# A change to a kernel

A Trainium2 kernel in raw Bass. Each change is traced through the code before it is run; then its result is given, and at the end why.

## The inputs

From the reference program:

~~~python
kernel_name = 'mk_macaron_d2_jaxref_r8_5d2359'
~~~

The reference program's inputs, by name, type and shape:

~~~text
L0_attn_hidden_states: float32 [4, 1024, 128]
L0_attn_W_in: float32 [512, 128]
L0_attn_conv_w1: float32 [256, 4]
L0_attn_conv_b1: float32 [256]
L0_attn_conv_w2: float32 [256, 4]
L0_attn_conv_b2: float32 [256]
L0_attn_conv_gates: float32 [2]
L0_attn_W_x: float32 [96, 256]
L0_attn_W_dt: float32 [256, 64]
L0_attn_b_dt: float32 [256]
L0_attn_A_log: float32 [256, 16]
L0_attn_D_param: float32 [256]
L0_attn_W_out: float32 [128, 256]
L0_ffn_W_r: float32 [128, 128]
L0_ffn_W_k: float32 [128, 128]
L0_ffn_W_v: float32 [128, 128]
L0_ffn_mu_r: float32 [128]
L0_ffn_mu_k: float32 [128]
L1_attn_gamma: float32 [128]
L1_attn_w_qkv: float32 [3072, 128]
L1_attn_w_out: float32 [128, 1024]
L1_ffn_router_w: float32 [8, 128]
L1_ffn_w1: float32 [8, 512, 128]
L1_ffn_b1: float32 [8, 512]
L1_ffn_w2: float32 [8, 128, 512]
L1_ffn_b2: float32 [8, 128]
~~~

## The kernel

This version passes the check below. Parts that the changes do not touch are left out, as marked.

~~~python
from contextlib import ExitStack
import numpy as np
# ... lines 3 to 8 stand in the diff
ALU = mybir.AluOpType
ACT = mybir.ActivationFunctionType
AX = mybir.AxisListType
P = 128
B, L, D = 4, 1024, 128
NT = B * L // P
TB = L // P
CH = 512
HALVES = L // CH
HALO = 6
LN_EPS = 1e-5
NB = 2
NS = 16
R = 64
BC = 2 * NS
KW = 4
H, DH = 8, 128
E, F = 8, 512
FC = F // P
MT = 72
XSLOTS = 8
YSLOTS = 4
assert MT % XSLOTS == 0 and MT >= 2 * NT + E - 1
class Scope:
    def __init__(self, nc, tag):
        self.nc, self.tag, self.stack, self.sems = nc, tag, ExitStack(), []
    def __enter__(self):
        return self
    def __exit__(self, *e):
        self.stack.__exit__(*e)
        if e[0] is None and self.sems:
            self.nc.clear_and_free_semaphores(self.sems)
            self.nc.all_engine_barrier()
    def sb(self, name, shape, dt=F32):
        return self.stack.enter_context(self.nc.sbuf_tensor(f"{self.tag}_{name}", shape, dt))
    def ps(self, name, shape, dt=F32):
        return self.stack.enter_context(self.nc.psum_tensor(f"{self.tag}_{name}", shape, dt))
    def sem(self, name):
        handle = self.nc.alloc_semaphore(f"{self.tag}_{name}")
        self.sems.append(handle)
        return handle
    def block(self):
        return self.stack.enter_context(self.nc.Block())
def load_phase(nc, g, A):
    with Scope(nc, "load") as s:
# ... lines 54 to 57 left out
        block = s.block()
        @block.sync
        def _(sp):
# ... lines 61 to 66 left out
        def _(act):
            for dst, name in g.weights:
                act.dma_start(dst, A[name]).then_inc(g.loaded, 16)
        @block.gpsimd
        def _(pool):
            pool.memset(g.ident[:, :], 0.0).then_inc(ident_zero, 1)
# ... lines 73 to 76 left out
        def _(dve):
            dve.memset(g.xnT[:, :, 0:HALO], 0.0).then_inc(halo_zero, 1)
def layernorm_phase(nc, g, tag, keep_tokens=False, rms_gamma=None):
    with Scope(nc, tag) as s:
# ... lines 81 to 91 left out
        waited = s.sem("waited")
# ... lines 93 to 99 left out
        block = s.block()
        @block.vector
        def _(dve):
# ... lines 103 to 106 left out
            dve.wait_ge(stats_done, B)
            dve.tensor_tensor(diff, stats[:, :, 1], stats[:, :, 4], ALU.subtract).then_inc(chain, 1)
            dve.tensor_tensor(total, stats[:, :, 1], stats[:, :, 4], ALU.add).then_inc(chain, 1)
            dve.tensor_tensor(m2, stats[:, :, 2], stats[:, :, 5], ALU.add).then_inc(chain, 1)
            dve.wait_ge(chain, 3)
            dve.tensor_tensor(diff, diff, diff, ALU.mult).then_inc(chain, 1)
            dve.tensor_scalar(mean, total, 0.5, None, ALU.mult).then_inc(chain, 1)
            dve.tensor_scalar(m2, m2, 1.0 / D, LN_EPS, ALU.mult, ALU.add).then_inc(chain, 1)
# ... lines 115 to 118 left out
            dve.reciprocal(rstd, std).then_inc(chain, 1)
            dve.wait_ge(chain, 7)
            if rms_gamma is not None:
# ... lines 122 to 124 left out
                dve.tensor_scalar(lengths, lengths, 1e-12, float(D) ** -0.5, ALU.max, ALU.mult).then_inc(chain, 1)
                dve.wait_ge(chain, 8)
                dve.reciprocal(total, lengths).then_inc(chain, 1)
                dve.wait_ge(chain, 9)
                dve.tensor_tensor(rstd, rstd, total, ALU.mult).then_inc(chain, 1)
# ... lines 130 to 141 left out
        def _(pe):
# ... lines 143 to 149 left out
        def _(act):
            act.sem_inc(psT_free, HALVES)
            act.wait_ge(var_ready, 1)
            act.activation(std, var, ACT.Sqrt).then_inc(std_ready, 1)
            if rms_gamma is not None:
                act.wait_ge(shift_ready, 1)
                with act.Fori(0, B) as b:
                    act.wait_ge(lengths_ready, b)
                    act.sem_inc(waited, 1)
                    for j in range(TB):
                        t = bass.ds(b * TB + j, 1)
                        last = act.activation(square[:, j, :], g.x[:, b * TB + j, :], ACT.Square,
                                              bias=shift[:, t], scale=rstd[:, t], accum_out=lengths[:, t])
                    last.then_inc(lengths_ready, 1)
                act.wait_ge(lengths_ready, B)
                act.activation(lengths, lengths, ACT.Sqrt).then_inc(roots_ready, 1)
            with act.Fori(0, B) as b:
                for h in range(HALVES):
                    act.wait_ge(transposed, HALVES * b + h + 1)
                    act.sem_inc(waited, 1)
                    out = g.xnT[:, b, HALO + h * CH:HALO + (h + 1) * CH]
                    if rms_gamma is None:
                        act.activation(out, psT[:, h, :], ACT.Copy).then_inc(psT_free, 1)
                    else:
                        act.activation(out, psT[:, h, :], ACT.Identity, scale=rms_gamma).then_inc(psT_free, 1)
        if keep_tokens:
            @block.sync
            def _(sp):
                for h in range(HALVES):
                    sp.sem_inc(rows_kept[h], 16)
# ... lines 180 to 184 left out
                for h in range(HALVES):
                    sp.wait_ge(rows_kept[h], 16 * (B + 1))
def ffn_phase(nc, g, tag):
    with Scope(nc, tag) as s:
# ... lines 189 to 198 left out
        ps_t = s.ps("ps_t", [P, HALVES, CH])
        consts = s.sem("consts")
        waited = s.sem("waited")
# ... lines 202 to 208 left out
        v_ready = s.sem("v_ready")
        prod_ready = s.sem("prod_ready")
        back = s.sem("back")
        added = s.sem("added")
        block = s.block()
        @block.scalar
        def _(act):
            act.wait_ge(g.loaded, g.LOADED)
            with act.Fori(0, B) as b:
                for h in range(HALVES):
                    for k in range(2):
                        act.wait_ge(mix_ready, 4 * b + 2 * h + k + 1)
                        act.sem_inc(waited, 1)
                        act.activation(part[:, k, :], g.xnT[:, b, HALO + h * CH:HALO + (h + 1) * CH], ACT.Identity,
                                       scale=mu[:, k:k + 1]).then_inc(part_ready, 1)
# ... lines 224 to 231 left out
        def _(pe):
            pe.wait_ge(g.loaded, g.LOADED)
            with pe.Fori(0, B) as b:
                for h in range(HALVES):
                    pe.wait_ge(added, HALVES * b)
# ... lines 237 to 240 left out
                for h in range(HALVES):
                    pe.wait_ge(square_ready, HALVES * b + h + 1)
                    pe.matmul(ps_v[:, h, :], w[:, 2, :], relu[:, h, :], start=True, stop=True).then_inc(v_ready, 1)
# ... lines 244 to 249 left out
        def _(dve):
            dve.wait_ge(g.loaded, g.LOADED)
            dve.tensor_scalar(one_minus[:, :], mu[:, :], -1.0, 1.0, ALU.mult, ALU.add).then_inc(consts, 1)
            dve.wait_ge(consts, 1)
            dve.sem_inc(mix_ready, 2)
            with dve.Fori(0, B) as b:
                for h in range(HALVES):
                    for k in range(2):
                        dve.wait_ge(part_ready, 4 * b + 2 * h + k + 1)
                        lo = HALO - 1 + h * CH
                        dve.scalar_tensor_tensor(out=mixed[:, h, k, :], in0=g.xnT[:, b, lo:lo + CH],
                                                 scalar=one_minus[:, k:k + 1], in1=part[:, k, :],
                                                 op0=ALU.mult, op1=ALU.add).then_inc(mix_ready, 1)
                for h in range(HALVES):
                    dve.wait_ge(gate_ready, HALVES * b + h + 1)
                    dve.wait_ge(v_ready, HALVES * b + h + 1)
                    dve.tensor_tensor(prod[:, h, :], gate[:, h, :], ps_v[:, h, :], ALU.mult).then_inc(prod_ready, 1)
                for h in range(HALVES):
                    dve.wait_ge(back, HALVES * b + h + 1)
                    x = g.x[:, bass.ds(b * TB + h * 4, 4), :]
                    dve.scalar_tensor_tensor(out=x, in0=ps_t[:, h, :].rearrange("p (j c) -> p j c", j=4), scalar=0.5,
                                             in1=x, op0=ALU.mult, op1=ALU.add).then_inc(added, 1)
def mamba_phase(nc, g, A):
    with Scope(nc, "mamba") as s:
# ... lines 274 to 302 left out
        bank = s.ps("bank", [P, 8, CH])
# ... lines 304 to 321 left out
        v_ready = s.sem("v_ready")
# ... lines 323 to 338 left out
        y_ready = s.sem("y_ready")
        projected = s.sem("projected")
        added = s.sem("added")
        block = s.block()
# ... lines 343 to 347 left out
        def _(pool):
            pool.memset(xin[:, :, 0:HALO], 0.0).then_inc(pick_steps, 1)
# ... lines 350 to 355 left out
            pool.sem_inc(read_ready, 4)
# ... lines 357 to 371 left out
        def _(act):
            act.wait_ge(g.loaded, g.LOADED)
            act.activation(gates[:, :], g.gates[:, :], ACT.Exp, accum_out=gsum[:, :]).then_inc(gate_exp, 1)
            act.activation(neg_a[:, :, :], g.a_log[:, :, :], ACT.Exp).then_inc(gate_exp, 1)
            with act.Fori(0, B) as b:
                for h in range(HALVES):
# ... lines 378 to 381 left out
                    for blk in range(NB):
                        for k in range(2):
                            act.wait_ge(conv_ready, 8 * b + 4 * h + 2 * blk + k + 1)
                            act.wait_ge(xc_ready, HALVES * b + h)
                            act.activation((silu1, silu2)[k][:, blk, :], bank[:, 2 + 2 * blk + k, :], ACT.Silu,
                                           bias=g.conv_b[:, blk, k:k + 1]).then_inc(silu_ready, 1)
                    for blk in range(NB):
                        act.wait_ge(z_ready, 4 * b + NB * h + blk + 1)
                        act.wait_ge(y_ready, NB * b)
                        act.activation(zs[:, blk, cols(h)], bank[:, 6 + blk, :], ACT.Silu).then_inc(zs_ready, 1)
                    act.wait_ge(low_ready, HALVES * b + h + 1)
                    act.activation(low[:, :], bank[0:R, 0, :], ACT.Copy).then_inc(low_copied, 1)
                    act.activation(bc_hi[:, :], bank[0:3 * BC, 1, :], ACT.Copy).then_inc(bc_split, 1)
                    act.activation(bc[0:BC, cols(h)], bank[0:BC, 1, :], ACT.Copy).then_inc(bc_split, 1)
                    act.wait_ge(bc_rest_ready, HALVES * b + h + 1)
                    act.activation(bc_mid[2 * BC:3 * BC, :], bc_rest[2 * BC:3 * BC, :], ACT.Copy).then_inc(bc_split, 1)
                    act.activation(bc[BC:2 * BC, cols(h)], bc_rest[BC:2 * BC, :], ACT.Copy).then_inc(bc_split, 1)
                    for blk in range(NB):
                        act.wait_ge(dt_ready, 4 * b + NB * h + blk + 1)
                        act.activation(v[:, blk, :], bank[:, 2 + blk, :], ACT.Identity, bias=g.b_dt[:, blk:blk + 1])\
                            .then_inc(v_ready, 1)
                    act.wait_ge(v_ready, 4 * b + NB * h + NB)
# ... lines 404 to 406 left out
                    act.activation(ex[:, :, :], mag[:, :, :], ACT.Exp, scale=-1.0).then_inc(ex_ready, 1)
                    act.wait_ge(ex_ready, HALVES * b + h + 1)
                    act.activation(ln[:, :, :], ex[:, :, :], ACT.Ln, bias=1.0).then_inc(ln_ready, 1)
# ... lines 410 to 421 left out
        def _(dve):
            dve.wait_ge(gate_exp, 2)
            dve.reciprocal(gsum[:, :], gsum[:, :]).then_inc(consts, 1)
            dve.tensor_scalar(g.neg_a[:, :, :], neg_a[:, :, :], -1.0, None, ALU.mult).then_inc(consts_done, 1)
# ... lines 426 to 430 left out
            dve.tensor_scalar(gates[:, :], gates[:, :], gsum[:, :], None, ALU.mult).then_inc(consts, 1)
            dve.wait_ge(consts, 2)
            dve.sem_inc(scanned, NB)
            with dve.Fori(0, B) as b:
                for h in range(HALVES):
# ... lines 436 to 440 left out
                    dve.scalar_tensor_tensor(out=xc[:, :, cols(h)], in0=silu2[:, :, :], scalar=gates[:, 1:2],
                                             in1=xc[:, :, cols(h)], op0=ALU.mult, op1=ALU.add).then_inc(xc_ready, 1)
                    dve.wait_ge(bc_split, 8 * b + 4 * h + 1)
                    dve.tensor_tensor(bc_rest[BC:2 * BC, :], bank[BC:2 * BC, 1, :], bc_hi[BC:2 * BC, :], ALU.subtract)
                    dve.tensor_tensor(bc_rest[2 * BC:3 * BC, :], bank[2 * BC:3 * BC, 1, :], bc_hi[2 * BC:3 * BC, :],
                                      ALU.subtract).then_inc(bc_rest_ready, 1)
                    dve.wait_ge(bc_split, 8 * b + 4 * h + 4)
                    dve.tensor_tensor(bc[2 * BC:3 * BC, cols(h)], bc_rest[2 * BC:3 * BC, :], bc_mid[2 * BC:3 * BC, :],
                                      ALU.subtract).then_inc(bc_ready, 1)
# ... lines 450 to 465 left out
                for n in range(NS):
                    for blk in range(NB):
                        dve.wait_ge(b_spread, NS * b + n + 1)
                        dve.wait_ge(scanned, NB * NS * b + NB * n + blk + 1)
                        dve.tensor_tensor(drive[:, blk, :], u[:, blk, :],
                                          bank[:, 0:2, :].rearrange("p k t -> p (k t)"), ALU.mult).then_inc(driven, 1)
                    for blk in range(NB):
# ... lines 473 to 476 left out
                        dve.tensor_tensor_scan(state[:, blk, :], decay[:, blk, :], drive[:, blk, :], 0.0,
                                               ALU.mult, ALU.add).then_inc(scanned, 1)
                for blk in range(NB):
                    dve.wait_ge(summed, NB * NS * b + NB * NS + NB)
                    dve.wait_ge(projected, b)
                    dve.scalar_tensor_tensor(out=y[:, blk, :], in0=xc[:, blk, :], scalar=g.d_param[:, blk:blk + 1],
                                             in1=bank[:, 4 + 2 * blk:6 + 2 * blk, :].rearrange("p k t -> p (k t)"),
                                             op0=ALU.mult, op1=ALU.add).then_inc(y_part, 1)
                for blk in range(NB):
                    dve.wait_ge(y_part, NB * b + blk + 1)
                    dve.wait_ge(zs_ready, 4 * b + 4)
                    dve.tensor_tensor(y[:, blk, :], y[:, blk, :], zs[:, blk, :], ALU.mult).then_inc(y_ready, 1)
                dve.wait_ge(projected, b + 1)
                xb = g.x[:, bass.ds(b * TB, TB), :]
                dve.tensor_tensor(xb, xb, bank[:, 0:2, :].rearrange("p k (j c) -> p (k j) c", c=D), ALU.add)\
                    .then_inc(added, 1)
        @block.tensor
        def _(pe):
            pe.wait_ge(consts_done, 1 + NB * 2 * KW)
            pe.wait_ge(pick_steps, 5)
            pe.sem_inc(summed, NB)
            with pe.Fori(0, B) as b:
                for h in range(HALVES):
                    pe.wait_ge(added, b)
# ... lines 501 to 509 left out
                    pe.wait_ge(v_ready, 4 * b + NB * h)
                    pe.wait_ge(silu_ready, 8 * b + 4 * h)
                    pe.wait_ge(c_copied, NS * b)
                    for blk in range(NB):
                        pe.wait_ge(x_copied, 2 * NB * b + NB * h + blk + 1)
                        for k in range(2):
                            for tap in range(KW):
                                at = HALO + h * CH - (k + 1) * (KW - 1 - tap)
# ... lines 518 to 535 left out
                pe.wait_ge(v_ready, 4 * b + 4)
# ... lines 537 to 556 left out
                pe.wait_ge(y_ready, NB * b + NB)
# ... lines 558 to 563 left out
        def _(sp):
            sp.wait_ge(added, B)
def load_experts_phase(nc, g, A):
    with Scope(nc, "fetch") as s:
        block = s.block()
        @block.sync
        def _(sp):
            for dst, name in g.late_weights:
                sp.dma_start(dst, A[name]).then_inc(g.late_loaded, 16)
def moe_route_phase(nc, g, tag):
    with Scope(nc, tag) as s:
# ... lines 575 to 579 left out
        first, second, both = field("first"), field("second"), field("both")
# ... lines 581 to 585 left out
        before = s.sb("before", [P, P], BF16)
# ... lines 587 to 622 left out
        block = s.block()
# ... lines 624 to 628 left out
        def _(pool):
# ... lines 630 to 641 left out
            pool.memset(before[:, :], 1.0).then_inc(before_zero, 1)
# ... lines 643 to 646 left out
        def _(pe):
            pe.wait_ge(g.late_loaded, g.LATE_LOADED)
            for t in range(NT):
                lo = HALO + (t % TB) * P
# ... lines 651 to 658 left out
            for T in range(2 * NT):
                if T % GROUP == 0:
                    pe.wait_ge(lists_ready, T // GROUP + 1)
# ... lines 662 to 665 left out
        def _(act):
            act.wait_ge(shifted, 1)
            act.activation(score[:, :, :], prob[:, :, :], ACT.Exp).then_inc(exp_ready, 1)
        @block.vector
        def _(dve):
# ... lines 671 to 678 left out
            dve.tensor_tensor(prob[:, :, :], logits, spread(top), ALU.subtract).then_inc(shifted, 1)
# ... lines 680 to 699 left out
            dve.tensor_tensor(g.weight[:, 0, :], p1[:, :], denom[:, :], ALU.mult).then_inc(rows_ready, 1)
            dve.tensor_tensor(g.weight[:, 1, :], p2[:, :], denom[:, :], ALU.mult).then_inc(rows_ready, 1)
# ... lines 702 to 747 left out
            dve.tensor_scalar(none[:, :], found[:, :], 0.0, float(4 * B * L), ALU.is_lt, ALU.mult).then_inc(chain, 1)
# ... lines 749 to 751 left out
            dve.tensor_tensor(found[:, :], found[:, :], none[:, :], ALU.add).then_inc(chain, 1)
# ... lines 753 to 757 left out
def moe_expert_phase(nc, g, tag):
    with Scope(nc, tag) as s:
        xs = s.sb("xs", [P, XSLOTS, D])
# ... lines 761 to 766 left out
        ps_t = s.ps("ps_t", [P, 2, CH])
# ... lines 768 to 776 left out
        y_ready = s.sem("y_ready")
        y_out = [s.sem(f"y_out{k}") for k in range(YSLOTS)]
        block = s.block()
# ... lines 780 to 790 left out
        def _(pool):
# ... lines 792 to 800 left out
            for n in range(MT):
                if n + XSLOTS - 2 < MT:
                    gather(n + XSLOTS - 2)
                pool.wait_ge(y_ready, n + 1)
# ... lines 805 to 811 left out
        def _(pe):
            def step(n, r, known):
                if on(known, 0):
# ... lines 815 to 818 left out
                    pe.transpose(ps_x[:, r % 2, 0:P], xs[:, k, :], g.ident[:, :]).then_inc(x_turned, 1)
# ... lines 820 to 833 left out
                if on(known, 3):
# ... lines 835 to 837 left out
                    pe.wait_ge(y_ready, n - 3 + 1 - 2 if known is None else max(known - 4, 0))
# ... lines 839 to 844 left out
        def _(act):
            act.sem_inc(xT_ready, 2)
            act.sem_inc(hT_ready, 2)
            def step(n, r, known):
                if on(known, 0):
# ... lines 850 to 852 left out
                    act.activation(xT[:, r % 2, :], ps_x[:, r % 2, 0:P], ACT.Copy).then_inc(xT_ready, 1)
# ... lines 854 to 861 left out
        def _(dve):
            dve.sem_inc(pre_ready, 2)
            def step(n, r, known):
# ... lines 865 to 872 left out
                if on(known, 3):
# ... lines 874 to 881 left out
                    dve.tensor_tensor(ys[:, k, :], ps_y[:, m_of(r), 0:D], g.b2[:, bass.ds(e * D, D)], ALU.add)\
                        .then_inc(y_ready, 1)
# ... lines 884 to 886 left out
def moe_combine_phase(nc, g, tag):
    with Scope(nc, tag) as s:
        GROUP = 4
        rows = s.sb("rows", [P, 2, NT, D])
        fetched = [s.sem(f"fetched{q}") for q in range(NT // GROUP)]
        half_added = s.sem("half_added")
        block = s.block()
        @block.sync
        def _(sp):
            src = g.expert_rows.rearrange("(k t p) c -> p k t c", p=P, t=NT)
            for q in range(NT // GROUP):
                some = slice(q * GROUP, (q + 1) * GROUP)
                for k in range(2):
                    sp.dma_start(rows[:, k, some, :], src[:, k, some, :]).then_inc(fetched[q], 16)
        @block.vector
        def _(dve):
            for q in range(NT // GROUP):
                dve.wait_ge(fetched[q], 16 * 2)
                for k in range(2):
                    for t in range(q * GROUP, (q + 1) * GROUP):
                        if k == 1:
                            dve.wait_ge(half_added, t + 1)
                        last = dve.scalar_tensor_tensor(out=g.x[:, t, :], in0=rows[:, k, t, :],
                                                        scalar=g.weight[:, k, t:t + 1], in1=g.x[:, t, :],
                                                        op0=ALU.mult, op1=ALU.add)
# ... lines 912 to 963 stand in the diff
            pool.memset(causal[:, :], 0.0).then_inc(mask_steps, 1)
            pool.wait_ge(mask_steps, 2)
            pool.affine_select(out=ident16[:, :], in_=ident16[:, :], compare_op=ALU.not_equal, fill=1.0,
# ... lines 967 to 1111 stand in the diff
        block = s.block()
        @block.sync
        def _(sp):
            view = out.rearrange("b (n p) c -> p (b n) c", p=P)
            for q in range(4):
                n = NT // 4
                sp.dma_start(view[:, q * n:(q + 1) * n, :], g.x[:, q * n:(q + 1) * n, :]).then_inc(stored, 16)
            sp.wait_ge(stored, 64)
class Shared:
    pass
STAGES = 6
SKIP = 0
def program(nc, A, out):
    _ = 0
    with ExitStack() as stack:
        g = Shared()
        g.x = stack.enter_context(nc.sbuf_tensor("x", [P, NT, D], F32))
        g.xnT = stack.enter_context(nc.sbuf_tensor("xnT", [P, B, HALO + L], F32))
        g.ident = stack.enter_context(nc.sbuf_tensor("ident", [P, P], F32))
        g.w_ffn = stack.enter_context(nc.sbuf_tensor("w_ffn", [P, 3, D], F32))
        g.mu = stack.enter_context(nc.sbuf_tensor("mu", [P, 2], F32))
        g.w_in = stack.enter_context(nc.sbuf_tensor("w_in", [P, 2 * NB * P], F32))
        g.w_x = stack.enter_context(nc.sbuf_tensor("w_x", [P, NB, R + 3 * BC], F32))
        g.w_dt = stack.enter_context(nc.sbuf_tensor("w_dt", [R, NB * P], F32))
        g.w_out = stack.enter_context(nc.sbuf_tensor("w_out", [P, NB, D], F32))
        g.conv_w = stack.enter_context(nc.sbuf_tensor("conv_w", [P, NB, 2 * KW], F32))
        g.conv_b = stack.enter_context(nc.sbuf_tensor("conv_b", [P, NB, 2], F32))
        g.b_dt = stack.enter_context(nc.sbuf_tensor("b_dt", [P, NB], F32))
        g.d_param = stack.enter_context(nc.sbuf_tensor("d_param", [P, NB], F32))
        g.a_log = stack.enter_context(nc.sbuf_tensor("a_log", [P, NB, NS], F32))
        g.neg_a = stack.enter_context(nc.sbuf_tensor("neg_a", [P, NB, NS], F32))
        g.gates = stack.enter_context(nc.sbuf_tensor("gates", [P, 2], F32))
# ... lines 1144 to 1147 left out
        g.loaded = stack.enter_context(nc.semaphore("loaded"))
        g.LOADED = 16 * len(g.weights)
        g.token_rows = nc.dram_tensor("token_rows", (B * L, D), F32, kind="Internal").ap()
        g.expert_rows = nc.dram_tensor("expert_rows", (2 * B * L, D), F32, kind="Internal").ap()
        load_phase(nc, g, A)
        if STAGES >= 1:
            layernorm_phase(nc, g, "ln0")
            ffn_phase(nc, g, "ffn0")
        if STAGES >= 2 and not SKIP:
            layernorm_phase(nc, g, "ln1")
            mamba_phase(nc, g, A)
        if STAGES >= 3:
            layernorm_phase(nc, g, "ln2")
            g.w1 = stack.enter_context(nc.sbuf_tensor("w1", [P, E * F], F32))
            g.w2 = stack.enter_context(nc.sbuf_tensor("w2", [P, E * F], F32))
            g.b1 = stack.enter_context(nc.sbuf_tensor("b1", [P, E * F], F32))
            g.b2 = stack.enter_context(nc.sbuf_tensor("b2", [P, E * D], F32))
            g.router = stack.enter_context(nc.sbuf_tensor("router", [P, E], F32))
            g.source = stack.enter_context(nc.sbuf_tensor("source", [P, MT], U32))
# ... lines 1167 to 1178 stand in the diff
            ffn_phase(nc, g, "ffn1")
        if STAGES >= 4:
            layernorm_phase(nc, g, "ln3", keep_tokens=True)
            moe_route_phase(nc, g, "route0")
            moe_expert_phase(nc, g, "experts0")
            moe_combine_phase(nc, g, "combine0")
        if STAGES >= 5:
            layernorm_phase(nc, g, "ln4", rms_gamma=g.gamma[:, 0:1])
            attention_phase(nc, g, A)
        if STAGES >= 6:
            layernorm_phase(nc, g, "ln5", keep_tokens=True)
            moe_route_phase(nc, g, "route1")
            moe_expert_phase(nc, g, "experts1")
            moe_combine_phase(nc, g, "combine1")
        store_phase(nc, g, out)
def laid_out(i):
    def t(a):
        return np.ascontiguousarray(np.asarray(a).T)
    def blocks(a):
        a = np.asarray(a)
        return np.ascontiguousarray(a.reshape(NB, P, -1).transpose(1, 0, 2))
    w_x = np.asarray(i["L0_attn_W_x"]).T
    return {
        "hidden": np.ascontiguousarray(np.asarray(i["L0_attn_hidden_states"]).reshape(B * L, D)),
        "w_ffn": np.stack([t(i["L0_ffn_W_r"]), t(i["L0_ffn_W_k"]), t(i["L0_ffn_W_v"])], axis=1),
        "mu": np.stack([np.asarray(i["L0_ffn_mu_r"]), np.asarray(i["L0_ffn_mu_k"])], axis=1),
        "w_in": t(i["L0_attn_W_in"]),
        "w_x": blocks(np.concatenate([w_x[:, :R]] + 3 * [w_x[:, R:]], axis=1)),
        "w_dt": t(i["L0_attn_W_dt"]),
        "w_out": blocks(t(i["L0_attn_W_out"])),
        "conv_w": blocks(np.concatenate([i["L0_attn_conv_w1"], i["L0_attn_conv_w2"]], axis=1)),
        "conv_b": blocks(np.stack([i["L0_attn_conv_b1"], i["L0_attn_conv_b2"]], axis=1)),
        "b_dt": blocks(i["L0_attn_b_dt"])[:, :, 0],
        "d_param": blocks(i["L0_attn_D_param"])[:, :, 0],
        "a_log": blocks(i["L0_attn_A_log"]),
        "w1": np.asarray(i["L1_ffn_w1"]).transpose(2, 0, 1).reshape(P, E * F),
# ... lines 1215 to 1221 stand in the diff
        "gates": np.broadcast_to(np.asarray(i["L0_attn_conv_gates"])[None], (P, 2)),
    }
def kernel(**inputs):
    import concourse.bacc as bacc
    from concourse.bass_utils import run_bass_kernel_spmd
    nc = bacc.Bacc("TRN2", target_bir_lowering=False, num_devices=1)
    arrays, aps = {}, {}
    for name, a in laid_out(inputs).items():
        a = np.ascontiguousarray(a)
        arrays[f"in_{name}"] = a
        aps[name] = nc.dram_tensor(f"in_{name}", a.shape, mybir.dt.from_np(a.dtype), kind="ExternalInput").ap()
    out = nc.dram_tensor("out_x", (B, L, D), F32, kind="ExternalOutput").ap()
    program(nc, aps, out)
    r = run_bass_kernel_spmd(nc, [arrays], core_ids=[0])
    return r.results[0]["out_x"]
~~~

## The check

Each version is built for the chip and then run in the instruction-level simulator with its race detector on. The run must end, and the outputs must be finite and agree with the reference within bounds. A version can fail by a data race, a semaphore race, a deadlock, NaN or inf, wrong values, a read of memory that it has not written, or a refusal by the build. The simulator fills memory that was never written with NaN and refuses most reads of bytes that still belong to an earlier tile. The race detector takes semaphore waits and drains, with what follows from them, as order. Queue order serves between TensorE's matmuls and transposes, except in the row-tile case below; on another engine it does not order a compute instruction's write after an earlier compute instruction's read, whatever the distance. It also counts as data races, when nothing orders them, two engines on one PSUM bank and 32-partition quadrant, reads included; two matmuls from different row tiles of one tiling mode into one bank and quadrant; and two Pool instructions in which different Q7 cores both read or both write the same 16 partitions, the cores being counted from each operand's start partition. A wait on an engine's compute instruction covers its earlier compute instructions. Most reads of SBUF or PSUM bytes last written under another tensor's name are refused, padding included.

## Change 1, to the kernel above

~~~diff
--- before.py
+++ after.py
@@ -3,6 +3,7 @@
 import concourse.bass as bass
 from concourse import mybir
 F32 = mybir.dt.float32
+F32R = mybir.dt.float32r
 BF16 = mybir.dt.bfloat16
 I32 = mybir.dt.int32
 U32 = mybir.dt.uint32
@@ -912,52 +913,61 @@
                         if k == 0:
                             last.then_inc(half_added, 1)
 def attention_phase(nc, g, A):
-    order = [("Q", 0), ("T", 0), ("S", 2), ("Q", 1), ("T", 1), ("S", 3), ("Q", 2), ("T", 2), ("S", 4), ("Q", 3),
-             ("T", 3), ("S", 5), ("PV", 0), ("T", 4), ("S", 6), ("PR", 0), ("T", 5), ("S", 7), ("Q", 4), ("T", 6),
-             ("Q", 5), ("T", 7), ("S", TB), ("PV", 1), ("S", TB + 1), ("PR", 1)]
-    parts = [[(lo, min(lo + 4, i + 1)) for lo in range(0, i + 1, 4)] for i in range(TB)]
-    upto = [sum(len(p) for p in parts[:i + 1]) for i in range(TB)]
-    NQ, NG = 6, TB // 4
-    with Scope(nc, "attn") as s:
-        xs = s.sb("xs", [P, L])
-        w = s.sb("w", [P, 2, 3 * DH])
-        q = s.sb("q", [P, 2, L])
-        k = s.sb("k", [P, 2, L])
-        v = s.sb("v", [P, 2, TB * DH])
-        probs = s.sb("probs", [P, 2, L])
-        pT = [s.sb(f"pT{G}", [P, 4 * (G + 1), CH]) for G in range(NG)]
-        oT = s.sb("oT", [P, NG, CH])
-        neg_max = s.sb("neg_max", [P, 2])
-        row_sum = s.sb("row_sum", [P, 2, TB])
-        inv_sum = s.sb("inv_sum", [P, NG, 4])
-        ident16 = s.sb("ident16", [P, P], BF16)
-        causal = s.sb("causal", [P, P], BF16)
-        ps_s = s.ps("ps_s", [P, 2, L])
-        ps_t = s.ps("ps_t", [P, 2, CH])
-        ps_q = s.ps("ps_q", [P, CH])
-        ps_o = s.ps("ps_o", [P, CH])
-        mask_steps = s.sem("mask_steps")
-        x_staged = s.sem("x_staged")
-        w_staged = s.sem("w_staged")
-        waited = s.sem("waited")
-        proj_ready = s.sem("proj_ready")
-        proj_copied = s.sem("proj_copied")
-        scores_ready = s.sem("scores_ready")
-        max_ready = s.sem("max_ready")
-        probs_ready = s.sem("probs_ready")
-        turned = s.sem("turned")
-        pT_copied = s.sem("pT_copied")
-        pv_ready = s.sem("pv_ready")
-        oT_copied = s.sem("oT_copied")
-        out_ready = s.sem("out_ready")
-        inv_ready = s.sem("inv_ready")
-        added = s.sem("added")
-        block = s.block()
-        def heads(eng, run):
-            with eng.Fori(0, B) as b:
-                with eng.Fori(0, H // 2) as pair:
-                    for slot in range(2):
-                        run(b * H + pair * 2 + slot, b, pair * 2 + slot, slot)
+    STEPS = 2 * TB
+    PAIRS = H // 2
+    projections = {1: ("y", 1, 0), 3: ("y", 1, 1), 5: ("v", 0, 0), 7: ("v", 0, 1),
+                   9: ("y", 2, 0), 11: ("y", 2, 1), 13: ("v", 0, 2), 15: ("v", 0, 3)}
+    at = sorted(projections)
+    before = {s: at[n - 1] for n, s in enumerate(at)}
+    V_CHUNKS = 4
+    parts = [[(lo, min(lo + 4, s % TB + 1)) for lo in range(0, s % TB + 1, 4)] for s in range(STEPS)]
+    upto = [sum(len(p) for p in parts[:s + 1]) for s in range(STEPS)]
+    UNITS = upto[-1]
+    PASSES = ((0, 0), (0, 1), (1, 0))
+    with Scope(nc, "attn") as s_:
+        xk = s_.sb("xk", [P, 2, 2, L], F32R)
+        xs = s_.sb("xs", [P, 2, L], F32R)
+        m_all = s_.sb("m_all", [P, 2, H * D], F32R)
+        n_all = s_.sb("n_all", [P, 2, H * D], F32R)
+        m = s_.sb("m", [P, 2, 2, D], F32R)
+        y = s_.sb("y", [P, 2, 2, L], F32R)
+        v = s_.sb("v", [P, 2, TB, 2 * D])
+        probs = s_.sb("probs", [P, 2, L])
+        pT = s_.sb("pT", [P, 2, L])
+        neg_max = s_.sb("neg_max", [P, 2])
+        row_sum = s_.sb("row_sum", [P, 4])
+        inv_sum = s_.sb("inv_sum", [P, 2])
+        ident16 = s_.sb("ident16", [P, P], BF16)
+        causal = s_.sb("causal", [P, P], BF16)
+        ps_s = s_.ps("ps_s", [P, 2, L])
+        ps_t = s_.ps("ps_t", [P, 2, CH])
+        ps_p = s_.ps("ps_p", [P, CH])
+        ps_o = s_.ps("ps_o", [P, CH])
+        mask_steps = s_.sem("mask_steps")
+        folded = s_.sem("folded")
+        fold_hi = s_.sem("fold_hi")
+        fold_lo = s_.sem("fold_lo")
+        x_hi = s_.sem("x_hi")
+        x_lo = s_.sem("x_lo")
+        x_staged = s_.sem("x_staged")
+        m_staged = s_.sem("m_staged")
+        waited = s_.sem("waited")
+        y_ready = s_.sem("y_ready")
+        y_hi = s_.sem("y_hi")
+        y_lo = s_.sem("y_lo")
+        v_ready = s_.sem("v_ready")
+        v_copied = s_.sem("v_copied")
+        scores_ready = s_.sem("scores_ready")
+        max_ready = s_.sem("max_ready")
+        probs_ready = s_.sem("probs_ready")
+        turned = s_.sem("turned")
+        pT_copied = s_.sem("pT_copied")
+        pv_ready = s_.sem("pv_ready")
+        inv_ready = s_.sem("inv_ready")
+        added = s_.sem("added")
+        block = s_.block()
+        def sequence(G):
+            return 0 if isinstance(G, int) else (G // PAIRS) % B
         @block.gpsimd
         def _(pool):
             pool.memset(ident16[:, :], 0.0).then_inc(mask_steps, 1)
@@ -967,145 +977,208 @@
                                base=0, pattern=[[-1, P]], channel_multiplier=1).then_inc(mask_steps, 1)
             pool.affine_select(out=causal[:, :], in_=causal[:, :], compare_op=ALU.is_ge, fill=-1e30,
                                base=0, pattern=[[-1, P]], channel_multiplier=1).then_inc(mask_steps, 1)
-            def stage_w(it, h, slot):
-                pool.wait_ge(proj_ready, NQ * it)
+            def stage_x(b, slot):
+                x = g.xnT[:, b, HALO:HALO + L]
+                pool.wait_ge(v_ready, V_CHUNKS * PAIRS * b + 1)
                 pool.sem_inc(waited, 1)
-                pool.tensor_copy(w[:, slot, :], g.w_qkv[:, bass.ds(h * 3 * DH, 3 * DH)]).then_inc(w_staged, 1)
+                pool.tensor_copy(xk[:, slot, 0, :], x).then_inc(x_hi, 1)
+                pool.wait_ge(x_hi, b + 1)
+                pool.sem_inc(waited, 1)
+                pool.tensor_tensor(xk[:, slot, 1, :], x, xk[:, slot, 0, :].bitcast(F32), ALU.subtract)\
+                    .then_inc(x_lo, 1)
+                pool.wait_ge(x_lo, b + 1)
+                pool.sem_inc(waited, 1)
+                pool.tensor_copy(xs[:, :, :], xk[:, slot, :, :]).then_inc(x_staged, 1)
+            def stage_m(head, h, slot):
+                pool.wait_ge(y_ready, 2 * head + 2)
+                pool.sem_inc(waited, 1)
+                pool.tensor_copy(m[:, slot, :, :], m_all[:, :, bass.ds(h * D, D)]).then_inc(m_staged, 1)
             with pool.Fori(0, B) as b:
-                pool.wait_ge(proj_ready, NQ * H * b + NQ)
-                pool.sem_inc(waited, 1)
-                pool.tensor_copy(xs[:, :], g.xnT[:, b, HALO:HALO + L]).then_inc(x_staged, 1)
-                with pool.Fori(0, H // 2) as pair:
+                stage_x(b, b % 2)
+                pool.wait_ge(fold_lo, 1)
+                with pool.Fori(0, PAIRS) as pair:
                     for slot in range(2):
-                        stage_w(b * H + pair * 2 + slot, pair * 2 + slot, slot)
-            stage_w(B * H, 0, 0)
-        def project(eng, it, c, slot):
-            eng.wait_ge(proj_copied, NQ * it + c)
-            if c == 0:
-                eng.wait_ge(w_staged, it + 1)
-            if c < 4:
-                last = eng.matmul(ps_q[:, :], w[:, slot, (c // 2) * DH:(c // 2 + 1) * DH],
-                                  xs[:, (c % 2) * CH:(c % 2 + 1) * CH], start=True, stop=True)
-            else:
-                for j in range(4):
-                    t = (c - 4) * 4 + j
-                    last = eng.matmul(ps_q[:, j * DH:(j + 1) * DH], xs[:, t * P:(t + 1) * P],
-                                      w[:, slot, 2 * DH:3 * DH], start=True, stop=True)
-            last.then_inc(proj_ready, 1)
-        def scores(eng, it, i, slot):
-            eng.wait_ge(proj_copied, NQ * it + 4)
-            eng.wait_ge(probs_ready, TB * it + i + 1)
-            n = (i + 1) * P
-            for lo in range(0, n, CH):
-                hi = min(lo + CH, n)
-                last = eng.matmul(ps_s[:, i % 2, lo:hi], q[:, slot, i * P:(i + 1) * P], k[:, slot, lo:hi],
-                                  start=True, stop=(hi < n))
-            last = eng.matmul(ps_s[:, i % 2, i * P:n], ident16[:, :], causal[:, :], start=False, stop=True)
-            last.then_inc(scores_ready, 1)
+                        stage_m(b * H + pair * 2 + slot, pair * 2 + slot, slot)
+            stage_m(B * H, 0, 0)
         @block.tensor
         def _(pe):
-            pe.sem_inc(proj_ready, NQ)
+            def project_y(G, c, head, slot):
+                pe.wait_ge(m_staged, head + 1)
+                b = sequence(G)
+                for k, (one, two) in enumerate(PASSES):
+                    last = pe.matmul(ps_p[:, :], m[:, slot, one, :], xk[:, b % 2, two, c * CH:(c + 1) * CH],
+                                     start=(k == 0), stop=(k == 2))
+                last.then_inc(y_ready, 1)
+            def project_v(G, c):
+                pe.wait_ge(x_staged, sequence(G) + 1)
+                pair = 0 if isinstance(G, int) else G % PAIRS
+                for j in range(2):
+                    t = 2 * c + j
+                    for k, (one, two) in enumerate(PASSES):
+                        last = pe.matmul(ps_p[:, j * 2 * D:(j + 1) * 2 * D], xs[:, one, t * P:(t + 1) * P],
+                                         n_all[:, two, bass.ds(pair * 2 * D, 2 * D)], start=(k == 0), stop=(k == 2))
+                last.then_inc(v_ready, 1)
+            def scores(G, s, head, slot):
+                i = s % TB
+                t = G * STEPS + s
+                pe.wait_ge(y_lo, 2 * head + i // 4 + 1)
+                pe.wait_ge(probs_ready, t + 1)
+                b = sequence(G)
+                n = (i + 1) * P
+                for lo in range(0, n, CH):
+                    hi = min(lo + CH, n)
+                    wide = max(hi, lo + 2 * P)
+                    for k, (one, two) in enumerate(PASSES):
+                        pe.matmul(ps_s[:, i % 2, lo:wide], y[:, slot, one, i * P:(i + 1) * P],
+                                  xk[:, b % 2, two, lo:wide], start=(k == 0), stop=(hi < n and k == 2))
+                pe.matmul(ps_s[:, i % 2, i * P:n], ident16[:, :], causal[:, :], start=False, stop=True)\
+                    .then_inc(scores_ready, 1)
+            def turn(G, s):
+                pe.wait_ge(probs_ready, G * STEPS + s + 3)
+                for n, (lo, hi) in enumerate(parts[s]):
+                    u = upto[s] - len(parts[s]) + n
+                    pe.wait_ge(pT_copied, UNITS * G + u + 1)
+                    for j in range(lo, hi):
+                        last = pe.transpose(ps_t[:, u % 2, (j - lo) * P:(j - lo + 1) * P],
+                                            probs[:, s % 2, j * P:(j + 1) * P], g.ident[:, :])
+                    last.then_inc(turned, 1)
+            def values(G, s):
+                i = s % TB
+                pe.wait_ge(pT_copied, UNITS * G + upto[s] + 2)
+                pe.wait_ge(v_copied, V_CHUNKS * G + V_CHUNKS)
+                pe.wait_ge(added, G * STEPS + s + 2)
+                for j in range(i + 1):
+                    last = pe.matmul(ps_o[:, 0:D], pT[:, s % 2, j * P:(j + 1) * P],
+                                     v[:, G % 2, j, (s // TB) * D:(s // TB + 1) * D], start=(j == 0), stop=(j == i))
+                last.then_inc(pv_ready, 1)
+            pe.sem_inc(v_ready, 1)
+            pe.sem_inc(y_ready, 4)
+            pe.sem_inc(pv_ready, 2)
+            pe.wait_ge(g.late_loaded, g.LATE_LOADED)
+            for h in range(H):
+                at = slice((h % 4) * D, (h % 4 + 1) * D)
+                w = slice(h * D, (h + 1) * D)
+                pe.matmul(ps_s[:, 0, (h // 4) * CH:(h // 4 + 1) * CH][:, at], g.w_qkv[:, 0, w], g.w_qkv[:, 1, w],
+                          start=True, stop=True)
+                last = pe.matmul(ps_s[:, 1, (h // 4) * CH:(h // 4 + 1) * CH][:, at], g.w_qkv[:, 2, w], g.w_o[:, w],
+                                 start=True, stop=True)
+            last.then_inc(folded, 1)
+            pe.wait_ge(fold_lo, 2)
             pe.wait_ge(x_staged, 1)
             pe.wait_ge(mask_steps, 4)
-            for c in range(NQ):
-                project(pe, 0, c, 0)
-            scores(pe, 0, 0, 0)
-            scores(pe, 0, 1, 0)
-            def head(it, b, h, slot):
-                for what, i in order:
-                    if what == "Q":
-                        project(pe, it + 1, i, 1 - slot)
-                    elif what == "S":
-                        scores(pe, it + i // TB, i % TB, slot if i < TB else 1 - slot)
-                    elif what == "T":
-                        pe.wait_ge(probs_ready, TB * it + i + 3)
-                        for n, (lo, hi) in enumerate(parts[i]):
-                            u = upto[i] - len(parts[i]) + n
-                            pe.wait_ge(pT_copied, upto[-1] * it + u + 1)
-                            for j in range(lo, hi):
-                                last = pe.transpose(ps_t[:, u % 2, (j - lo) * P:(j - lo + 1) * P],
-                                                    probs[:, i % 2, j * P:(j + 1) * P], g.ident[:, :])
-                            last.then_inc(turned, 1)
-                    elif what == "PV":
-                        pe.wait_ge(pT_copied, upto[-1] * it + upto[4 * i + 3] + 2)
-                        pe.wait_ge(proj_copied, NQ * it + NQ)
-                        pe.wait_ge(added, NG * it + i)
-                        for j in range(4 * i + 4):
-                            lo = max(0, j - 4 * i) * P
-                            last = pe.matmul(ps_o[:, lo:CH], v[:, slot, j * DH:(j + 1) * DH], pT[i][:, j, lo:CH],
-                                             start=(j == 0), stop=(j == 4 * i + 3))
-                        last.then_inc(pv_ready, 1)
-                    else:
-                        pe.wait_ge(oT_copied, NG * it + i + 1)
-                        for j in range(4):
-                            last = pe.matmul(ps_o[:, j * D:(j + 1) * D], oT[:, i, j * P:(j + 1) * P],
-                                             g.w_o[:, bass.ds(h * D, D)], start=True, stop=True)
-                        last.then_inc(out_ready, 1)
-            heads(pe, head)
-        def take_projection(act, it, c, slot):
-            act.wait_ge(proj_ready, NQ * it + c + 1 + NQ)
-            if c < 4:
-                dst = (q, k)[c // 2][:, slot, (c % 2) * CH:(c % 2 + 1) * CH]
-            else:
-                dst = v[:, slot, (c - 4) * CH:(c - 3) * CH]
-            act.activation(dst, ps_q[:, :], ACT.Copy, scale=DH ** -0.5 if c < 2 else 1.0).then_inc(proj_copied, 1)
-        def exponentials(act, it, i, slot):
-            act.wait_ge(max_ready, TB * it + i + 1)
-            n = (i + 1) * P
-            act.activation(probs[:, i % 2, 0:n], ps_s[:, i % 2, 0:n], ACT.Exp, bias=neg_max[:, i % 2:i % 2 + 1],
-                           accum_out=row_sum[:, slot, i:i + 1]).then_inc(probs_ready, 1)
+            for c in range(2):
+                if c > 0:
+                    pe.wait_ge(y_lo, c)
+                project_y(0, c, 0, 0)
+            pe.wait_ge(y_lo, 2)
+            for c in range(V_CHUNKS):
+                if c > 0:
+                    pe.wait_ge(v_copied, c)
+                project_v(0, c)
+            for s in range(2):
+                scores(0, s, 0, 0)
+            with pe.Fori(0, B * PAIRS) as G:
+                for s in range(STEPS):
+                    r = s + 2
+                    scores(G + r // STEPS, r % STEPS, 2 * G + r // TB, (r // TB) % 2)
+                    turn(G, s)
+                    if s > 0:
+                        values(G, s - 1)
+                    if s in projections:
+                        kind, ahead, c = projections[s]
+                        was, ahead_was, c_was = projections[before[s]]
+                        if was == "y":
+                            pe.wait_ge(y_lo, 2 * (2 * G + ahead_was) + c_was + 1)
+                        else:
+                            pe.wait_ge(v_copied, V_CHUNKS * (G + (s > before[s])) + c_was + 1)
+                        if kind == "y":
+                            project_y(G + ahead // 2, c, 2 * G + ahead, ahead % 2)
+                        else:
+                            project_v(G + 1, c)
+                values(G, STEPS - 1)
         @block.scalar
         def _(act):
+            def take_y(c, head, slot):
+                act.wait_ge(y_ready, 2 * head + c + 1 + 4)
+                act.activation(y[:, slot, 0, c * CH:(c + 1) * CH], ps_p[:, :], ACT.Copy).then_inc(y_hi, 1)
+            def take_v(G, c):
+                act.wait_ge(v_ready, V_CHUNKS * G + c + 1 + 1)
+                act.sem_inc(waited, 1)
+                act.activation(v[:, G % 2, 2 * c:2 * c + 2, :].rearrange("p t c -> p (t c)"), ps_p[:, :], ACT.Copy)\
+                    .then_inc(v_copied, 1)
+            def exponentials(G, s):
+                t = G * STEPS + s
+                i = s % TB
+                act.wait_ge(max_ready, t + 1)
+                n = (i + 1) * P
+                act.activation(probs[:, s % 2, 0:n], ps_s[:, s % 2, 0:n], ACT.Exp, bias=neg_max[:, s % 2:s % 2 + 1],
+                               accum_out=row_sum[:, s % 4:s % 4 + 1]).then_inc(probs_ready, 1)
             act.sem_inc(probs_ready, 2)
-            for c in range(NQ):
-                take_projection(act, 0, c, 0)
-            exponentials(act, 0, 0, 0)
-            exponentials(act, 0, 1, 0)
-            def head(it, b, h, slot):
-                for what, i in order:
-                    if what == "Q":
-                        take_projection(act, it + 1, i, 1 - slot)
-                    elif what == "S":
-                        act.wait_ge(pT_copied, upto[-1] * it + upto[i - 2] + 2)
-                        exponentials(act, it + i // TB, i % TB, slot if i < TB else 1 - slot)
-                    elif what == "PV":
-                        act.wait_ge(pv_ready, NG * it + i + 1)
-                        act.activation(oT[:, i, :], ps_o[:, :], ACT.Copy).then_inc(oT_copied, 1)
-            heads(act, head)
-        def maxima(dve, it, i):
-            dve.wait_ge(scores_ready, TB * it + i + 1)
-            dve.tensor_reduce(neg_max[:, i % 2:i % 2 + 1], ps_s[:, i % 2, 0:(i + 1) * P], AX.X, ALU.max, negate=True)\
-               .then_inc(max_ready, 1)
+            act.wait_ge(folded, 1)
+            act.activation(m_all[:, 0, :], ps_s[:, 0, :], ACT.Copy, scale=DH ** -0.5).then_inc(fold_hi, 1)
+            act.activation(n_all[:, 0, :], ps_s[:, 1, :], ACT.Copy).then_inc(fold_hi, 1)
+            for c in range(2):
+                take_y(c, 0, 0)
+            for c in range(V_CHUNKS):
+                take_v(0, c)
+            for s in range(2):
+                exponentials(0, s)
+            with act.Fori(0, B * PAIRS) as G:
+                for s in range(STEPS):
+                    act.wait_ge(turned, UNITS * G + upto[s])
+                    exponentials(G + (s + 2) // STEPS, (s + 2) % STEPS)
+                    if s in projections:
+                        kind, ahead, c = projections[s]
+                        if kind == "y":
+                            take_y(c, 2 * G + ahead, ahead % 2)
+                        else:
+                            take_v(G + 1, c)
         @block.vector
         def _(dve):
+            def rest_of_y(c, head, slot):
+                dve.wait_ge(y_hi, 2 * head + c + 1)
+                dve.tensor_tensor(y[:, slot, 1, c * CH:(c + 1) * CH], ps_p[:, :],
+                                  y[:, slot, 0, c * CH:(c + 1) * CH].bitcast(F32), ALU.subtract).then_inc(y_lo, 1)
+            def maxima(G, s):
+                dve.wait_ge(scores_ready, G * STEPS + s + 1)
+                dve.tensor_reduce(neg_max[:, s % 2:s % 2 + 1], ps_s[:, s % 2, 0:(s % TB + 1) * P], AX.X, ALU.max,
+                                  negate=True).then_inc(max_ready, 1)
+            def add(G, s):
+                t = G * STEPS + s
+                dve.wait_ge(inv_ready, t + 1)
+                dve.wait_ge(pv_ready, t + 3)
+                x = g.x[:, (G // PAIRS) * TB + s % TB, :]
+                dve.scalar_tensor_tensor(out=x, in0=ps_o[:, 0:D], scalar=inv_sum[:, s % 2:s % 2 + 1], in1=x,
+                                         op0=ALU.mult, op1=ALU.add).then_inc(added, 1)
             dve.sem_inc(pT_copied, 2)
-            maxima(dve, 0, 0)
-            maxima(dve, 0, 1)
-            def head(it, b, h, slot):
-                for what, i in order:
-                    if what == "S":
-                        maxima(dve, it + i // TB, i % TB)
-                    elif what == "T":
-                        G = i // 4
-                        for n, (lo, hi) in enumerate(parts[i]):
-                            u = upto[i] - len(parts[i]) + n
-                            dve.wait_ge(turned, upto[-1] * it + u + 1)
-                            dve.wait_ge(pv_ready, NG * it)
-                            dve.tensor_copy(pT[G][:, lo:hi, (i % 4) * P:(i % 4 + 1) * P],
-                                            ps_t[:, u % 2, 0:(hi - lo) * P].rearrange("p (j c) -> p j c", c=P))\
-                               .then_inc(pT_copied, 1)
-                    elif what == "PR":
-                        dve.wait_ge(probs_ready, TB * it + 4 * i + 4 + 2)
-                        dve.reciprocal(inv_sum[:, i, :], row_sum[:, slot, 4 * i:4 * i + 4]).then_inc(inv_ready, 1)
-                        dve.wait_ge(inv_ready, NG * it + i + 1)
-                        dve.wait_ge(out_ready, NG * it + i + 1)
-                        for j in range(4):
-                            x = g.x[:, b * TB + (4 * i + j), :]
-                            last = dve.scalar_tensor_tensor(out=x, in0=ps_o[:, j * D:(j + 1) * D],
-                                                            scalar=inv_sum[:, i, j:j + 1], in1=x,
-                                                            op0=ALU.mult, op1=ALU.add)
-                        last.then_inc(added, 1)
-            heads(dve, head)
+            dve.sem_inc(added, 2)
+            for k, (to, scale) in enumerate(((m_all, DH ** -0.5), (n_all, 1.0))):
+                dve.wait_ge(fold_hi, k + 1)
+                dve.scalar_tensor_tensor(out=to[:, 1, :], in0=ps_s[:, k, :], scalar=scale, in1=to[:, 0, :].bitcast(F32),
+                                         op0=ALU.mult, op1=ALU.subtract).then_inc(fold_lo, 1)
+            for c in range(2):
+                rest_of_y(c, 0, 0)
+            for s in range(2):
+                maxima(0, s)
+            with dve.Fori(0, B * PAIRS) as G:
+                for s in range(STEPS):
+                    t = G * STEPS + s
+                    maxima(G + (s + 2) // STEPS, (s + 2) % STEPS)
+                    dve.wait_ge(probs_ready, t + 3)
+                    dve.wait_ge(added, t + 1)
+                    dve.reciprocal(inv_sum[:, s % 2:s % 2 + 1], row_sum[:, s % 4:s % 4 + 1]).then_inc(inv_ready, 1)
+                    for n, (lo, hi) in enumerate(parts[s]):
+                        u = upto[s] - len(parts[s]) + n
+                        dve.wait_ge(turned, UNITS * G + u + 1)
+                        dve.wait_ge(pv_ready, t + 1)
+                        dve.tensor_copy(pT[:, s % 2, lo * P:hi * P], ps_t[:, u % 2, 0:(hi - lo) * P])\
+                            .then_inc(pT_copied, 1)
+                    if s > 0:
+                        add(G, s - 1)
+                    if s in projections and projections[s][0] == "y":
+                        _, ahead, c = projections[s]
+                        rest_of_y(c, 2 * G + ahead, ahead % 2)
+                add(G, STEPS - 1)
 def store_phase(nc, g, out):
     with Scope(nc, "store") as s:
         stored = s.sem("stored")
@@ -1167,12 +1240,12 @@
             g.target = stack.enter_context(nc.sbuf_tensor("target", [P, MT], U32))
             g.weight = stack.enter_context(nc.sbuf_tensor("weight", [P, 2, NT], F32))
             g.owner = stack.enter_context(nc.sbuf_tensor("owner", [1, MT], I32))
-            g.w_qkv = stack.enter_context(nc.sbuf_tensor("w_qkv", [P, H * 3 * DH], F32))
+            g.w_qkv = stack.enter_context(nc.sbuf_tensor("w_qkv", [P, 3, H * D], F32))
             g.w_o = stack.enter_context(nc.sbuf_tensor("w_o", [P, H * D], F32))
             g.gamma = stack.enter_context(nc.sbuf_tensor("gamma", [P, 1], F32))
             g.late_loaded = stack.enter_context(nc.semaphore("late_loaded"))
             g.late_weights = [(g.w1[:, :], "w1"), (g.w2[:, :], "w2"), (g.b1[:, :], "b1"), (g.b2[:, :], "b2"),
-                              (g.router[:, :], "router"), (g.w_qkv[:, :], "w_qkv"), (g.w_o[:, :], "w_o"),
+                              (g.router[:, :], "router"), (g.w_qkv[:, :, :], "w_qkv"), (g.w_o[:, :], "w_o"),
                               (g.gamma[:, :], "gamma")]
             g.LATE_LOADED = 16 * len(g.late_weights)
             load_experts_phase(nc, g, A)
@@ -1215,7 +1288,7 @@
         "w2": np.asarray(i["L1_ffn_w2"]).reshape(E, D, FC, P).transpose(3, 0, 2, 1).reshape(P, E * F),
         "b1": np.broadcast_to(np.asarray(i["L1_ffn_b1"]).reshape(1, E * F), (P, E * F)),
         "b2": np.broadcast_to(np.asarray(i["L1_ffn_b2"]).reshape(1, E * D), (P, E * D)),
-        "w_qkv": np.asarray(i["L1_attn_w_qkv"]).reshape(3, H, DH, D).transpose(3, 1, 0, 2).reshape(D, 3 * H * DH),
+        "w_qkv": np.asarray(i["L1_attn_w_qkv"]).reshape(3, H, DH, D).transpose(2, 0, 1, 3).reshape(DH, 3, H * D),
         "w_o": np.asarray(i["L1_attn_w_out"]).reshape(D, H, DH).transpose(2, 1, 0).reshape(DH, H * D),
         "gamma": np.asarray(i["L1_attn_gamma"])[:, None],
         "router": t(i["L1_ffn_router_w"]),
~~~

### Trace

1. The diff, hunk by hunk.
 - Imports: adds `F32R`.
 - Attention head: new tables and buffers (`xk`, `xs`, `m_all`, `n_all`, `m`, `y`, `v`, `probs`, `pT`); `ps_s` 4 banks, `ps_t` 2, `ps_p` 1, `ps_o` 1; new semaphores.
 - Engine bodies: Pool splits x into high and low parts and stages `m`. PE folds the weights, projects y and v, and does scores, transposes and values. ACT and DVE follow. The outer loop is `Fori(0, B * PAIRS)` with 16 steps.
 - `g.w_qkv` becomes `[P, 3, H*D]`, its DMA operand follows, and `laid_out` transposes to (DH, 3, H*D).

2. Algebra. The fold gives `g.w_qkv[:,0,w].T @ g.w_qkv[:,1,w]` = Wq^T Wk. `project_y` gives M^T x = Wk^T q, and y^T x is q·k. `n_all` = Wv^T Wo^T, so x^T n is already in output space. The value matmul gives [queries, D], added with `inv_sum`. The host order (2,0,1,3) gives (DH,3,H,D) and matches. `DH ** -0.5` sits in both the high and the low half of `m_all`. The algebra holds.

3. Space. Scope: 16+8+8+8+2+16+16+8+8 = 90 KiB, plus 544 bytes, is 92704. Printed persistent tensors total 111444 bytes (x 16384, xnT 16480, w1/w2/b1 49152, w_qkv 12288, the rest small). The sum is 204148 against about 212,800 usable, about 8,700 spare. PSUM is 8 banks of 8. It fits.

4. Fold. Are the `ps_s` banks shared unsafely? ACT reads `ps_s[:,0,:]`, then `ps_s[:,1,:]`. DVE starts on index 0 after `fold_hi` 1, when ACT can only be on index 1, which is other banks; it starts on index 1 after 2. PE reuses `ps_s` only after `pe.wait_ge(fold_lo, 2)`. Several `start=True` matmuls share a bank, but each is a complete result in its own columns, and the Trainium skill's PSUM page says `first_mm` clears bits, not data.

5. Pool staging. `stage_x(0)` needs `v_ready` 1, given by `pe.sem_inc(v_ready, 1)`. For b=1 the wait is 17: pairs 0–3 make 16 chunks, the last in trip G=2, so every reader of the single `xs` is done. At b=2, slot 0 of `xk` is rewritten at `v_ready` 33, met in G=6; sequence 0's scores ended in G=3. For `stage_m(head)`, head 2 waits for 6 = 4 + head 0's two; head 32 waits for 66 = 4 + 2·31, so head 30 is done. These agree with two slots.

6. Does `project_y` read a new sequence's `xk` without waiting on `x_staged`? At G=3, s=9 it reads `xk[:, 1]` for head 8 and waits `m_staged` >= 9. Pool issues that ninth copy after `stage_x(1)`, and by the check a wait on a compute instruction covers its engine's earlier compute instructions. Closed by `pe.wait_ge(m_staged, head + 1)`. Pool's own chain hi → low → `xs` has `x_hi` and `x_lo` waits. `project_v` waits `x_staged` itself; at G=3, s=5 it needs 2, and `stage_x(1)` was released at the end of G=2, so there is no cycle.

7. The one `ps_p` bank. At s=1 the predecessor is step 15 of the last trip: wait `v_copied` >= 4G+4, true after the prologue for G=0. s=3: `y_lo` 2(2G+1)+1. s=5: 4G+4. s=7: `v_copied` 4(G+1)+1. s=9: 4(G+1)+2. s=11: 2(2G+2)+1. s=13: 2(2G+2)+2. s=15: 4(G+1)+3. Each is exactly the preceding consumer. For y, DVE's `y_lo` comes after ACT's `y_hi`, so both reads are done and the two engines never overlap on the bank.

8. Is y overwritten early? Slot 1 is refilled at s=1. Its readers, head 2G-1, were scored at s=6..13 of the previous trip, earlier on PE than the projection whose `y_ready` ACT awaits. Slot 0 is refilled at s=9; head 2G's scores end at s=5. Score r=8 (s=6) needs chunk 0 from s=1, r=12 (s=10) chunk 1 from s=3, r=16 (s=14) chunk 0 of the next head from s=9. Keys come from `xk`, so chunk 1 is not needed for early queries.

9. Scores. `wide = max(hi, lo + 2 * P)`: i=0 writes 0:256, i=4 writes 512:768, always inside the parity's two banks and inside L. `k == 0` starts the bank, the mask matmul adds in the last 128 columns, and only 0:n is read. Reuse waits `probs_ready` t+1, which with 2 preloaded means exponential t-2 is finished; that also frees `neg_max` for `maxima`.

10. Softmax buffers. ACT writes `probs` for s+2 after `turned` reaches UNITS·G+upto[s]. UNITS = 24, so `ps_t` parity carries across trips. `row_sum` has four slots: exponential s+2 reuses s-2's, whose reciprocal precedes `maxima(s+2)` on DVE, and ACT waits `max_ready`. `inv_sum` has two: the reciprocal waits `added` t+1, meaning add t-2 is done.

11. pT and values. DVE writes `pT[:, s % 2]` after `pv_ready` t+1, so values t-2 is done. `values` waits `pT_copied` upto[s]+2, `v_copied` 4G+4 and `added` t+2 (add t-1 done), so `ps_o` is free. `v[:, (G+1) % 2]` is rewritten by ACT after a `v_ready` that PE issues later than `values(G-1, 15)`. Row x is revisited eight adds later, and the `added` wait covers that.

12. Deadlock? Step 0 of G=0: PE needs exponential 0, supplied by the prologue; DVE does `maxima(2)`, then copies. Step s: PE does scores s+2, transposes s, values s-1, projection; DVE does maxima s+2, copies s, add s-1, rest of y; ACT awaits transposes s, then exponential s+2, then takes. At most two units occur per step, so transposes wait only on earlier steps' copies. Each dependency points backwards in this order. At G=15, head 32 is staged by the final `stage_m(B * H, 0, 0)`, sequence(16) is 0, and all counts are fed.

13. Operands. DVE's subtract takes one PSUM input, `ps_p`; Pool touches only SBUF. Both fp32r operands are written through F32R outputs before use. If the cast does not round, the low part would be zero and accuracy would fall; the Trainium skill's DMA page says a float32r destination always casts, but does not describe engine rounding. `.bitcast(F32)` reads the stored high part, so three passes keep nearly fp32 accuracy where the rounding is as the code intends. `waited` is incremented by two engines, but nothing waits on it.

14. Weighing. No buffer, bank or count is out of step. The riskiest access is the new-sequence `xk` read in `project_y`, closed by the `m_staged` wait. Remaining doubt lies in fp32r rounding and register expressions such as `(G // PAIRS) % B`. The forecast is a pass.

Verdict before the run: it passes the check (chance of passing: 80 in 100).

### Result

The version passed the check.

## Why change 1 passed

A near version failed with a data race:

~~~text
PsumBankConflict: PSUM bank conflict (core 0): PE WRITE(attn_ps_p) and the earlier DVE READ(attn_ps_p) both use PSUM bank 6, partitions 0-31, and nothing orders them: the earlier instruction is DVE instruction #1091 and engine PE is only synchronized with DVE instructions through #1090.
Prior Instruction I-8573 : DVE TensorTensor wait:S[attn_y_hi]>=1 out=[dt.float32r@attn_y_set+1024:[[4096, 128], [1, 512]]] in=[dt.float32@attn_ps_p_set:[[512, 128], [1, 512]], dt.float32@attn_y_set:[[4096, 128], [1, 512]]] op=AluOpType.subtract  update:S[attn_y_lo]++1
[cut]
~~~

From that version to this one (the hunks that bear on the fault; 4 others are left out):

~~~diff
--- before.py
+++ after.py
@@ -1004,6 +1003,5 @@
         @block.tensor
         def _(pe):
-            def project_y(G, c, n, head, slot):
-                pe.wait_ge(proj_taken, n + 1)
+            def project_y(G, c, head, slot):
                 pe.wait_ge(m_staged, head + 1)
                 b = sequence(G)
@@ -1071,7 +1068,12 @@
             pe.wait_ge(mask_steps, 4)
             for c in range(2):
-                project_y(0, c, c, 0, 0)
+                if c > 0:
+                    pe.wait_ge(y_lo, c)
+                project_y(0, c, 0, 0)
+            pe.wait_ge(y_lo, 2)
             for c in range(V_CHUNKS):
-                project_v(0, c, 2 + c)
+                if c > 0:
+                    pe.wait_ge(v_copied, c)
+                project_v(0, c)
             for s in range(2):
                 scores(0, s, 0, 0)
@@ -1085,9 +1087,13 @@
                     if s in projections:
                         kind, ahead, c = projections[s]
-                        n = FIRST + 8 * G + number[s]
+                        was, ahead_was, c_was = projections[before[s]]
+                        if was == "y":
+                            pe.wait_ge(y_lo, 2 * (2 * G + ahead_was) + c_was + 1)
+                        else:
+                            pe.wait_ge(v_copied, V_CHUNKS * (G + (s > before[s])) + c_was + 1)
                         if kind == "y":
-                            project_y(G + ahead // 2, c, n, 2 * G + ahead, ahead % 2)
+                            project_y(G + ahead // 2, c, 2 * G + ahead, ahead % 2)
                         else:
-                            project_v(G + 1, c, n)
+                            project_v(G + 1, c)
                 values(G, STEPS - 1)
         @block.scalar
@@ -1100,6 +1106,5 @@
                 act.sem_inc(waited, 1)
                 act.activation(v[:, G % 2, 2 * c:2 * c + 2, :].rearrange("p t c -> p (t c)"), ps_p[:, :], ACT.Copy)\
-                    .then_inc(proj_taken, 1)
-                act.sem_inc(v_copied, 1)
+                    .then_inc(v_copied, 1)
             def exponentials(G, s):
                 t = G * STEPS + s
@@ -1135,5 +1140,4 @@
                 dve.tensor_tensor(y[:, slot, 1, c * CH:(c + 1) * CH], ps_p[:, :],
                                   y[:, slot, 0, c * CH:(c + 1) * CH].bitcast(F32), ALU.subtract).then_inc(y_lo, 1)
-                dve.sem_inc(proj_taken, 1)
             def maxima(G, s):
                 dve.wait_ge(scores_ready, G * STEPS + s + 1)
~~~

It holds because each refill of the single `ps_p` bank waits on a count that the previous reader itself raises. `rest_of_y` ends in `.then_inc(y_lo, 1)` on the subtract, and `take_v` ends in `.then_inc(v_copied, 1)` on the copy. PE waits for these in the prologue (`pe.wait_ge(y_lo, c)`, `pe.wait_ge(y_lo, 2)`, `pe.wait_ge(v_copied, c)`) and through `before[s]` in the loop.

The near version waited on `proj_taken`, which DVE raised by a separate `dve.sem_inc(proj_taken, 1)` after the subtract. The message names that subtract: `wait:S[attn_y_hi]>=1`, reading `attn_ps_p`, bank 6, updating `attn_y_lo`. Output offset 1024 makes it slot 0, chunk 0, low half, and the wait for 1 makes it head 0. PE was "only synchronized with DVE instructions through #1090", while the read is #1091. The PE write is likely the prologue's second `project_y`, whose only wait for the bank's reader was `pe.wait_ge(proj_taken, n + 1)`.

The deciding rule is on the Trainium skill's PSUM page: an increment attached to an engine instruction fires on completion, while a sequencer's own semaphore operation waits only for earlier instructions to be dispatched. The message shows the checker treating it the same way. On a chip the near version could collide in that bank (not run).

The trace in hindsight. The forecast was right. Step 7 decided it: its eight loop waits recount correctly, and it ties `y_lo` to the last reader of the bank. It did not recount the prologue waits, where the near version likely failed; they are 1 and 2 for `y_lo`, then 1, 2 and 3 for `v_copied`, and they hold. Step 3 rested on left-out lines among the persistent tensors; the build settles the space. Step 14 left fp32r rounding and the register expressions open; the pass settles both for the simulator, and says nothing of rounding on the chip.

To carry over. When one PSUM bank is handed between engines, check that the refill is ordered after the last reading instruction, as by a wait on an increment attached to it or to a later compute instruction of its engine, in the prologue as well as the loop; a separate `sem_inc` after the read, with no covering wait or drain between, does not show that the read has finished.
